# A change to a kernel

A Trainium2 kernel in raw Bass. Each change is traced through the code before it is run; then its result is given, and at the end why.

## The inputs

The reference program's inputs, by name, type and shape:

~~~text
x: float32 [8, 256, 144]
cond_1152: float32 [8, 144]
L0_cond_W_qkv: float32 [144, 432]
L0_cond_b_qkv: float32 [432]
L0_cond_W_proj: float32 [144, 144]
L0_cond_b_proj: float32 [144]
L0_cond_W_fc1: float32 [144, 576]
L0_cond_b_fc1: float32 [576]
L0_cond_W_fc2: float32 [576, 144]
L0_cond_b_fc2: float32 [144]
L0_cond_W_ada: float32 [144, 864]
L0_cond_b_ada: float32 [864]
L1_cond_P: float32 [144, 64]
L1_cond_W: float32 [2016, 144]
L1_cond_b: float32 [2016]
~~~

## The kernel

This version passes the check below. Parts that the changes do not touch are left out, as marked.

~~~python
from contextlib import ExitStack
import concourse.bass as bass
from concourse import mybir
F32 = mybir.dt.float32
BF16 = mybir.dt.bfloat16
ACT = mybir.ActivationFunctionType
ALU = mybir.AluOpType
AX = mybir.AxisListType
def cond_seq_program(nc, x, cond, w_qkv, b_qkv, w_proj, b_proj, w_fc1, b_fc1, w_fc2, b_fc2,
                     w_ada, b_ada, p_mat, w_rot, b_rot, out):
    B, L, C = x.shape
    H = 16
    D = C // H
    FF = w_fc1.shape[1]
    R = p_mat.shape[1]
    NV = w_rot.shape[0]
    LT = L // 128
    NT = B * LT
    CB = C - 128
    QC = 96
    NQ = 2 * C // QC
    FC = FF // 128
    FL = FF - 128 * FC
    G = H // 4
    H2 = H // 2
    SR = 6 * CB + 3
    KS = 6 * D
# ... lines 28 to 30 left out
    BP = B // 2
# ... lines 32 to 41 left out
    with ctx:
        def sb(name, shape, dt=F32):
            return ctx.enter_context(nc.sbuf_tensor(name, shape, dt))
# ... lines 45 to 53 left out
        half_i = sb("half_i", [2 * R, BP, R])
        below = sb("below", [R, R])
        onesb = sb("onesb", [3 * H2 * 2, L], BF16)
        wqkv_a = sb("wqkv_a", [128, 3 * C])
        wqkv_b = sb("wqkv_b", [CB + 1, 3 * C])
        wqk_a = sb("wqk_a", [128, 2 * C])
        wqkv_r = sb("wqkv_r", [SR, 3 * C], BF16)
        wfc1_r = sb("wfc1_r", [SR, FF], BF16)
        wqk_r = sb("wqk_r", [SR, 2 * C], BF16)
# ... lines 63 to 72 stand in the diff
        pbm = sb("pbm", [CB, R])
        wr = sb("wr", [VP, VR, C])
        wrT_a = sb("wrT_a", [128, NV])
        late = sb("late", [128, B * L])
        wrT_b = late[0:CB + 1, 0:NV]
# ... lines 78 to 94 left out
        aa = sb("aa", [2 * R, BP, 2, R])
        a2 = sb("a2", [2 * R, BP, R])
        q0 = sb("q0", [2 * R, BP, R])
# ... lines 98 to 104 stand in the diff
        pT = sb("pT", [R, C])
        qtu = sb("qtu", [R, C])
        qsq = sb("qsq", [R, C])
# ... lines 108 to 114 stand in the diff
        srow = sb("srow", [R, R])
        sdia = sb("sdia", [R, R])
        scol = sb("scol", [R, 1])
        ss = sb("ss", [2 * R, R])
        xin = sb("xin", [128, NT, C])
# ... lines 120 to 132 left out
        hTa = sb("hTa", [128, 2, L])
        hTr = sb("hTr", [SR, 2, L], BF16)
        qk32 = sb("qk32", [QC, NQ, L])
        qkr = sb("qkr", [QC, NQ, L])
        parts = sb("parts", [QC, 3, NQ, L], BF16)
# ... lines 138 to 145 left out
        wqk_b = pex[0:CB + 1, 2, :, :].rearrange("p j l -> p (j l)")[:, 0:2 * C]
        oT = sb("oT", [128, 2, G, L])
# ... lines 148 to 159 stand in the diff
        m4 = pb("m4", [128, 512])
        m7 = pb("m7", [128, 512])
        shared = {4: m4, 5: pst[1][:, 0:2, :].rearrange("p a l -> p (a l)"),
                  6: pst[1][:, 2:4, :].rearrange("p a l -> p (a l)"), 7: m7}
        st_bank = [pst[0][:, 2 * i:2 * i + 2, :].rearrange("p a l -> p (a l)") for i in range(2)]
        S = {}
        def s(name):
            if name not in S:
                S[name] = sem(name)
            return S[name]
        place = {}
        count = {4: 0, 5: 0, 6: 0, 7: 0}
        def claim(pe, bank, name, b):
            k = count[bank]
            count[bank] += 1
            place[name, b] = bank, k
            if k:
                pe.wait_ge(s(f"bank{bank}_drained"), k)
            return shared[bank]
        def filled(ins, name, b):
            ins.then_inc(s(f"bank{place[name, b][0]}_filled"), 1)
        def await_fill(eng, name, b):
            bank, k = place[name, b]
            eng.wait_ge(s(f"bank{bank}_filled"), k + 1)
            return shared[bank]
        def drained(ins, name, b):
            ins.then_inc(s(f"bank{place[name, b][0]}_drained"), 1)
        def await_drain(eng, name, b):
            bank, k = place[name, b]
            eng.wait_ge(s(f"bank{bank}_drained"), k + 1)
# ... lines 190 to 215 left out
        def _(pe):
            mm = nc.tensor.matmul
            tr = nc.tensor.transpose
            def project(o, a, b, wa, wb):
                mm(o, a, wa, start=True, stop=False)
                return mm(o, b, wb, start=False, stop=True)
# ... lines 222 to 269 left out
            def modulation_rests():
                pe.wait_ge(s("own_ready"), 2)
                mm(st_bank[0][:, :], ones[:, :], own[:, :, :, :].rearrange("a b i c -> a (b i c)"), start=True, stop=True).then_inc(s("msr_filled"), 1)
# ... lines 273 to 281 left out
            def entries(bank):
                await_drain(pe, "wrT", 6)
                await_drain(pe, "wrT", 7)
# ... lines 285 to 300 left out
            def times_square(bank):
                pe.wait_ge(s("qq_ready"), 2)
                m = claim(pe, bank, "e0", 0)
                for p in range(BP):
                    for e in range(2):
                        for half in (slice(0, R), slice(R, 2 * R)):
                            at = (2 * p + e) * R
                            last = mm(m[half, at:at + R], a2[half, p, :], qq[half, p, e, :], start=True, stop=True)
                filled(last, "e0", 0)
            def square(n, bank):
                pe.wait_ge(s("ef_ready"), n + 1)
                m = claim(pe, bank, "square", n)
                for p in range(BP):
                    for e in range(2):
                        for half in (slice(0, R), slice(R, 2 * R)):
                            at = (2 * p + e) * R
                            last = mm(m[half, at:at + R], ef[half, p, 1 - e, :], ef[half, p, e, :], start=True, stop=True)
                filled(last, "square", n)
            def rotate_basis(i, bank):
# ... lines 320 to 326 stand in the diff
                pe.wait_ge(s("normed"), n + 1)
                if n < 2:
                    if n:
                        pe.wait_ge(s("hTf_ready"), n)
                    for lt in range(LT):
                        last = tr(ps[1][0:CB, 128 * lt:128 * lt + 128], hb[:, n % 2, lt, 128:C], ident[:, :])
# ... lines 333 to 335 left out
                if n < 2:
                    filled(last, "hT", n)
# ... lines 338 to 341 left out
                filled(last, "hT", n)
            def qk(name, chunks, b, bank, part=None):
                if part in (None, 0):
                    await_drain(pe, "hT", b)
                    claim(pe, bank, name, b)
                    if b < 2:
                        pe.wait_ge(s("hTf_ready"), b + 1)
                m = shared[bank]
                for c in chunks:
                    cols = slice(QC * c, QC * c + QC)
                    if b < 2:
                        last = project(m[0:QC, (c % 2) * L:(c % 2) * L + L], wqk_a[:, cols], wqk_b[:, cols], hTa[:, b % 2, :], hTf[:, b, :])
                        continue
                    last = project(m[0:QC, (c % 2) * L:(c % 2) * L + L], wqk_a[:, cols], wqk_r[:, cols], hTa[:, b % 2, :], hTr[:, b % 2, :])
                if part in (None, 1):
                    filled(last, name, b)
            def values(b, bank):
                m = claim(pe, bank, "values", b)
                for lt in range(LT):
                    rows = slice(128 * lt, 128 * lt + 128)
                    if b < 2:
                        last = project(m[:, C * lt:C * lt + C], hTa[:, b % 2, rows], hTf[:, b, rows], wqkv_a[:, 2 * C:3 * C], wqkv_b[:, 2 * C:3 * C])
                        continue
                    last = project(m[:, C * lt:C * lt + C], hTa[:, b % 2, rows], hTr[:, b % 2, rows], wqkv_a[:, 2 * C:3 * C], wqkv_r[:, 2 * C:3 * C])
                filled(last, "values", b)
            def maxima(b, n):
                g, lt = divmod(n, LT)
                if n == 0:
# ... lines 370 to 374 left out
                for i in range(2):
                    for e in range(2):
                        ins = mm(ps[e][:, L * i:L * i + L], qs[64 * e:64 * e + KS, b % 3, 2 * g + i, 128 * lt:128 * lt + 128],
                                 ks[64 * e:64 * e + KS, b % 3, 2 * g + i, :], start=True, stop=True)
                        if i == 1:
                            ins.then_inc(s(f"max{e}_filled"), 1)
            def shift(b, hf, bank):
                pe.wait_ge(s("shift_ready"), 2 * b + hf + 1)
                m = claim(pe, bank, f"nmT{hf}", b)
# ... lines 384 to 409 left out
            def by_token(t, lt, bank):
                await_drain(pe, "oT3", t)
# ... lines 412 to 425 left out
            def projection(t, bank):
                await_drain(pe, "oc", t)
                m = claim(pe, bank, "proj", t)
                for lt in range(LT):
                    rows = slice(128 * lt, 128 * lt + 128)
# ... lines 431 to 497 left out
            mm(m4[0:R, 0:R], pbm[:, :], pbm[:, :], start=False, stop=True).then_inc(s("gram_filled"), 1)
            tr(ps[0][0:R, 0:128], pa[:, :], ident[:, :])
            tr(ps[0][0:R, 128:C], pbm[:, :], ident[0:CB, 0:CB]).then_inc(s("pT_filled"), 1)
# ... lines 501 to 530 left out
            pe.wait_ge(s("pT_ready"), 1)
            for t in range(-1, B):
# ... lines 533 to 548 stand in the diff
                m = claim(pe, 6, "x2T", b)
                filled(two_chunks(m, xin[:, LT * b:LT * b + LT, :]), "x2T", b)
            def down_projection(b, lt):
                if lt == 0:
# ... lines 553 to 574 stand in the diff
                pe.wait_ge(s(f"max{i}_done"), NS * B)
            for t in range(-1, B + 1):
# ... lines 577 to 583 stand in the diff
                    by_token(B - 1, 0, 6)
# ... lines 585 to 591 stand in the diff
                    chain(mlp_steps(t, 2))
                if real(t - 1):
# ... lines 594 to 608 left out
                if t >= 0 and real(t + 2):
# ... lines 610 to 620 stand in the diff
            def then(ins):
                steps[0] += 1
                ins.then_inc(s("dve_step"), 1)
                dve.wait_ge(s("dve_step"), steps[0])
            def eliminate(k):
                dve.wait_ge(s("g_row"), k + 1)
                then(nc.vector.reciprocal(gp[:, 0:1], m4[0:R, 0:1]))
                then(nc.vector.scalar_tensor_tensor(out=gp[:, 1:2], in0=gm[:, k:k + 1], scalar=gp[:, 0:1], in1=below[:, k:k + 1], op0=ALU.mult, op1=ALU.mult))
                nc.vector.scalar_tensor_tensor(out=gm[:, k + 1:k + R + 1], in0=m4[0:R, 1:R + 1], scalar=gp[:, 1:2], in1=gm[:, k + 1:k + R + 1],
                                               op0=ALU.mult, op1=ALU.add).then_inc(s("g_ready"), 1)
                dve.wait_ge(s("g_ready"), k + 2)
            def basis(i):
                if i == 0:
                    dve.wait_ge(s("linvT_filled"), 1)
                    nc.vector.tensor_copy(linvT[:, :], m4[0:R, 0:R]).then_inc(s("linvT_ready"), 1)
                elif i == 1:
                    dve.wait_ge(s("qtu_filled"), 1)
                    then(nc.vector.tensor_copy(qtu[:, :], m4[0:R, 0:C]))
                    then(nc.vector.tensor_tensor(qsq[:, :], qtu[:, :], qtu[:, :], ALU.mult))
                    nc.vector.tensor_reduce(qn[:, 0:1], qsq[:, :], AX.X, ALU.add).then_inc(s("qn_ready"), 1)
                elif i == N_BASIS - 2:
                    dve.wait_ge(s("qn_root"), 1)
                    nc.vector.tensor_scalar(qt[:, :], qtu[:, :], qn[:, 4:5], None, ALU.mult).then_inc(s("qt_ready"), 1)
# ... lines 644 to 650 stand in the diff
            def reflect(k):
                row = m4[0:R, 0:R - k]
# ... lines 653 to 659 left out
                nc.vector.scalar_tensor_tensor(out=qst[:, k + 1:R], in0=row[:, 1:R - k], scalar=piv[:, 1:2], in1=qst[:, k + 1:R],
                                               op0=ALU.mult, op1=ALU.add).then_inc(s("sign_ready"), 1)
# ... lines 662 to 681 left out
            def normalised():
                dve.wait_ge(s("dev0_ready"), 1)
                for lt in range(LT):
                    ins = nc.vector.tensor_scalar(hb[:, 0, lt, :], xin[:, lt, :], negmu[:, lt:lt + 1], rstd[:, lt:lt + 1], ALU.add, ALU.mult)
                ins.then_inc(s("normed"), 1)
            def modulation_columns():
                dve.wait_ge(s("adaT_filled"), 1)
                dve.wait_ge(s("one_more_ready"), 2)
                nc.vector.tensor_tensor(adaT[:, :, :].rearrange("p i b -> p (i b)"), st_bank[1][:, 0:4 * B],
                                        one_more[:, :, :].rearrange("p i b -> p (i b)"), ALU.add).then_inc(s("adaT_ready"), 1)
                nc.vector.tensor_tensor(adaTr[:, :, :].rearrange("p i b -> p (i b)"), st_bank[1][0:CB, 4 * B:6 * B],
                                        one_more[0:CB, 0:2, :].rearrange("p i b -> p (i b)"), ALU.add).then_inc(s("adaT_ready"), 1)
            def last_channels(n):
# ... lines 695 to 697 left out
                nc.vector.tensor_scalar(hTf[0:CB, n, :], ps[1][0:CB, 0:L], adaTr[:, 1, n:n + 1], adaTr[:, 0, n:n + 1], ALU.mult, ALU.add).then_inc(s("hTf_ready"), 1)
# ... lines 699 to 723 left out
            def statistics(tiles, name):
                for t in tiles:
                    ins = nc.vector.bn_stats(bst[:, t, :], xin[:, t, :])
                then(ins)
                for t in tiles:
                    ins = nc.vector.bn_aggr(mv[:, t, :], bst[:, t, :])
                ins.then_inc(s(name), 1)
            def generator():
                m = await_fill(dve, "upT", 0)
                mb = m[0:R, :].rearrange("p (b n) -> p b n", n=R)
                then(nc.vector.tensor_tensor(q0[0:R, :, :], up[:, 0:BP, :], mb[:, 0:BP, :], ALU.subtract))
                ins = nc.vector.tensor_tensor(q0[R:2 * R, :, :], up[:, BP:B, :], mb[:, BP:B, :], ALU.subtract)
                drained(ins, "upT", 0)
                await_drain(dve, "upT", 0)
                for i in range(2):
                    nc.vector.tensor_scalar(aa[:, :, i, :], q0[:, :, :], (-1.0) ** i * 2.0 ** -SQUARINGS, None, ALU.mult).then_inc(s("aa_ready"), 1)
            def polynomial():
                m = await_fill(dve, "a2", 0)
                dve.wait_ge(s("aa_ready"), 2)
                dve.wait_ge(s("half_ready"), 3)
                ins = nc.vector.tensor_copy(a2[:, :, :], m[:, 0:BP * R].rearrange("p (b n) -> p b n", n=R))
                drained(ins, "a2", 0)
                await_drain(dve, "a2", 0)
                then(nc.vector.scalar_tensor_tensor(out=q0[:, :, :], in0=a2[:, :, :], scalar=1.0 / 24, in1=half_i[:, :, :], op0=ALU.mult, op1=ALU.add))
                for i in range(2):
                    nc.vector.scalar_tensor_tensor(out=qq[:, :, i, :], in0=aa[:, :, i, :], scalar=1.0 / 6, in1=q0[:, :, :],
                                                   op0=ALU.mult, op1=ALU.add).then_inc(s("qq_ready"), 1)
            ef_flat = ef[:, :, :, :].rearrange("p b e n -> p (b e n)")
            def exponential_of_scaled():
                m = await_fill(dve, "e0", 0)
                ins = nc.vector.tensor_tensor(ef_flat, m[:, :], aa[:, :, :, :].rearrange("p b e n -> p (b e n)"), ALU.add)
                drained(ins, "e0", 0)
                await_drain(dve, "e0", 0)
                dve.sem_inc(s("ef_ready"), 1)
            def squared(n):
                m = await_fill(dve, "square", n)
                ins = nc.vector.scalar_tensor_tensor(out=ef_flat, in0=ef_flat, scalar=2.0, in1=m[:, :], op0=ALU.mult, op1=ALU.add)
                drained(ins, "square", n)
                await_drain(dve, "square", n)
                dve.sem_inc(s("ef_ready"), 1)
            def signs():
# ... lines 765 to 768 left out
                then(nc.vector.tensor_reduce(scol[:, :], sdia[:, :], AX.X, ALU.add))
                then(nc.vector.tensor_scalar(ss[0:R, :], srow[:, :], scol[:, 0:1], None, ALU.mult))
                then(nc.vector.tensor_copy(ss[R:2 * R, :], ss[0:R, :]))
            def signed_exponential():
                for e in range(2):
                    half = slice(R * e, R * e + R)
                    nc.vector.tensor_tensor(efs[:, BP * e:BP * e + BP, :], ef[half, :, 1, :], ss[half, :].unsqueeze(1).to_broadcast([R, BP, R]),
                                            ALU.mult).then_inc(s("efs_ready"), 1)
# ... lines 777 to 783 stand in the diff
            def maximum(b, n, e):
                g, lt = divmod(n, LT)
# ... lines 786 to 788 left out
                nc.vector.tensor_reduce(nm[:, lt, e, 2 * g:2 * g + 2], ps[e][:, :].rearrange("p (h l) -> p h l", h=2),
                                        AX.X, ALU.max, negate=True).then_inc(s(f"max{e}_done"), 1)
            def shift(b, hf):
                for e in range(2):
                    dve.wait_ge(s(f"max{e}_done"), NS * b + 4 * hf + 4)
                if b:
                    await_fill(dve, f"nmT{hf}", b - 1)
# ... lines 796 to 798 left out
            def by_token(t, lt):
                mh = await_fill(dve, f"tt{lt}", t)[:, :].rearrange("p (h e) -> p h e", e=32)
                then(nc.vector.reciprocal(rden[:, lt, :], mh[:, :, D]))
                if t and lt == 0:
                    await_fill(dve, "oc", t - 1)
                ins = nc.vector.tensor_tensor(otok[:, lt, 0:C].rearrange("p (h d) -> p h d", d=D), mh[:, :, 0:D],
                                              rden[:, lt, :].unsqueeze(2).to_broadcast([128, H, D]), ALU.mult)
                drained(ins, f"tt{lt}", t)
            def gated(name, b, which, to):
                m = await_fill(dve, name, b)
# ... lines 809 to 812 left out
                ins = nc.vector.tensor_tensor(to, m[:, 0:LT * C].rearrange("p (t c) -> p t c", t=LT),
                                              gates[:, which, b:b + 1, :].to_broadcast([128, LT, C]), ALU.mult)
                drained(ins, name, b)
# ... lines 816 to 818 left out
            def turn_a(t):
                for n in range(NS):
# ... lines 821 to 841 left out
                    if n == 2 and t == 1:
                        await_fill(dve, "wrT", 6)
                        await_fill(dve, "wrT", 7)
# ... lines 845 to 855 left out
            nc.vector.tensor_copy(gm[:, 0:R], m4[0:R, 0:R]).then_inc(s("g_ready"), 1)
            dve.wait_ge(s("g_ready"), 1)
            for k in range(PROLOGUE_STEPS):
# ... lines 859 to 871 left out
                if k == 4:
                    rest_of("qk2", 0, 2, 1)
                    dve.wait_ge(s("pT_filled"), 1)
                    nc.vector.tensor_copy(pT[:, :], ps[0][0:R, 0:C]).then_inc(s("pT_ready"), 1)
# ... lines 876 to 885 left out
            rest_of("qk01", 1, 0, 2)
# ... lines 887 to 893 stand in the diff
            mlp_statistics(B - 2)
# ... lines 895 to 907 left out
            signs()
# ... lines 909 to 918 stand in the diff
            nc.scalar.activation(cexp[:, :], csb[:, :], ACT.Exp, scale=-1.0).then_inc(s("cexp_ready"), 1)
            act.dma_start(wqkv_a[:, :], w_qkv[0:128, :]).then_inc(s("wqkva_loaded"), 16)
# ... lines 921 to 923 left out
            nc.scalar.copy(siluT_a[:, :], st_bank[1][:, 0:B]).then_inc(s("siluT_ready"), 1)
            nc.scalar.copy(siluT_b[:, :], st_bank[1][0:CB + 1, B:2 * B]).then_inc(s("siluT_ready"), 1)
            def by_dimension(dst, src, done):
                for k in range(2):
                    for e in range(2):
                        nc.scalar.copy(dst[:, C * k:C * k + C].rearrange("p (d x) -> p d x", x=H)[:, :, H2 * e:H2 * e + H2],
                                       src[:, C * k:C * k + C].rearrange("p (h x) -> p x h", x=2 * D)[:, D * e:D * e + D, :]).then_inc(s(done), 1)
            act.wait_ge(s("wqkva_loaded"), 16)
            by_dimension(wqk_a, wqkv_a, "wqk_ready")
            act.wait_ge(s("ada_filled"), 1)
            for i in range(2):
                n = 6 * C // 4
                nc.scalar.copy(ada[:, n * i:n * i + n], st_bank[0][32 * i:32 * i + B, 0:n]).then_inc(s("ada_copied"), 1)
            def wrT(j):
                m = await_fill(act, "wrT", j)
                i, b = divmod(j, 2)
                dst, k = (wrT_b, CB) if b else (wrT_a, 128)
                drained(nc.scalar.copy(dst[0:k, :].rearrange("k (p r) -> k r p", r=VR)[:, 4 * i:4 * i + 4, :],
                                       m[0:k, 0:4 * VP].rearrange("k (r p) -> k r p", p=VP)), "wrT", j)
            def v_quarters():
                m = await_fill(act, "v", 0)
                for i in range(4):
                    ins = nc.scalar.copy(vsb[:, 1 + 504 * i:505 + 504 * i], m[32 * i:32 * i + B, 0:504])
                drained(ins, "v", 0)
            def high_part(name, b, c0, n):
                m = await_fill(act, name, b)
                if b:
                    act.wait_ge(s("part0_written"), 16 * b)
                both = m[0:QC, 0:n * L].rearrange("p (c l) -> p c l", c=n)
                nc.scalar.copy(parts[:, 0, c0:c0 + n, :], both).then_inc(s("hi_ready"), 1)
# ... lines 954 to 957 left out
            def evac_hT(n):
                m = await_fill(act, "hT", n)
# ... lines 960 to 965 stand in the diff
                    act.wait_ge(s("fc1_filled"), n - B - 1)
                ins = nc.scalar.activation(hTa[:, n % 2, :], m[:, 0:L], ACT.Identity, bias=adaT[:, 2 * which, b:b + 1], scale=adaT[:, 2 * which + 1, b:b + 1])
                if n < 2:
                    drained(ins, "hT", n)
                    return
                drained(nc.scalar.copy(hTr[:, n % 2, :], m[0:SR, L:L + L // 2].bitcast(BF16)), "hT", n)
            def evac_qk(name, b, c0, n):
                m = await_fill(act, name, b)
# ... lines 974 to 977 left out
                both = m[0:QC, 0:n * L].rearrange("p (c l) -> p c l", c=n)
                nc.scalar.copy(qk32[:, c0:c0 + n, :], both).then_inc(s("qk_kept"), 1)
                drained(nc.scalar.copy(parts[:, 0, c0:c0 + n, :], both), name, b)
            def evac_values(b):
                m = await_fill(act, "values", b)
                if b == 0:
                    act.wait_ge(s("ve_zeroed"), 2)
                if b >= 3:
                    await_fill(act, "oT3", b - 3)
                ins = nc.scalar.copy(ve[:, b % 3, :, :, 0:D], m[:, 0:LT * C].rearrange("p (t h d) -> p t h d", t=LT, d=D))
                drained(ins, "values", b)
                await_drain(act, "values", b)
                act.sem_inc(s("values_used"), 1)
            def exp(t, n):
                u = NS * t + n
                act.wait_ge(s("scores_filled"), u + 1)
                if n % 2 == 0 and u >= 4:
                    before = u // 2 - 2
                    await_fill(act, f"oT{before % G}", before // G)
                nc.scalar.activation(pex[:, n % 4, :, :], pst[0][:, :, :], ACT.Exp, scale=ATT_SCALE).then_inc(s("exp_done"), 1)
            def evac_oT(t, g):
                m = await_fill(act, f"oT{g}", t)
                if g == 0 and t >= 2:
                    await_fill(act, "tt1", t - 2)
                drained(nc.scalar.copy(oT[:, t % 2, g, :], m[:, 0:L]), f"oT{g}", t)
            def shift(b, hf):
                m = await_fill(act, f"nmT{hf}", b)
                if b:
                    act.wait_ge(s("shift_loaded"), 64 * (b - 1) + 32 * hf + 32)
                drained(nc.scalar.copy(nmT[:, hf, :], m[0:2 * H2, 0:L // 2].bitcast(BF16)), f"nmT{hf}", b)
            def channels(t):
                m = await_fill(act, "oc", t)
# ... lines 1010 to 1016 stand in the diff
                        exp(t, n)
# ... lines 1018 to 1057 left out
            nc.scalar.copy(msr[:, :, :, :].rearrange("p b i c -> p (b i c)"), st_bank[0][:, :]).then_inc(s("msr_ready"), 1)
# ... lines 1059 to 1061 left out
            by_dimension(wqk_r, wqkv_r, "wqk_stacked")
# ... lines 1063 to 1065 left out
            def gelu(b):
                act.wait_ge(s("fc1_filled"), b + 1)
# ... lines 1068 to 1074 stand in the diff
                if t == 0:
                    channels(B - 1)
                if real(t + 1):
                    gelu(t + 1)
# ... lines 1079 to 1087 stand in the diff
        def _(sp):
# ... lines 1089 to 1092 left out
            sp.dma_start(xin[:, 0:4, :], xv[:, 0:4, :]).then_inc(s("x0_loaded"), 16)
# ... lines 1094 to 1100 left out
            sp.dma_start(xin[:, 4:NT, :], xv[:, 4:NT, :]).then_inc(s("x1_loaded"), 16)
            sp.dma_start(wr[:, :, :], w_rot.rearrange("(p r) k -> p r k", r=VR)).then_inc(s("wr_loaded"), 16)
            sp.dma_start(wrT_b[CB:CB + 1, :], b_rot.rearrange("(a n) -> a n", a=1)).then_inc(s("wr_loaded"), 16)
            sp.dma_start(wfc1_a[:, :], w_fc1[0:128, :]).then_inc(s("mlp_loaded"), 16)
# ... lines 1105 to 1112 stand in the diff
                    sp.dma_start(dst[CB * i:CB * i + CB, :], wpart[0:CB, part, at:at + n]).then_inc(s(name), 16)
                sp.dma_start(dst[6 * CB:SR, :], wpart[CB:CB + 1, :, at:at + n]).then_inc(s(name), 16)
            stack_weights(wqkv_r, 0, 3 * C, "wstack_loaded", 4)
# ... lines 1116 to 1118 left out
            def parts_out(b):
# ... lines 1120 to 1123 left out
                else:
                    await_drain(sp, "qk01", b)
                    await_drain(sp, "qk2", b)
                sp.dma_start(scr_qk[0].rearrange("(c p) n -> p c n", p=QC), parts[:, 0, :, :]).then_inc(s("part0_written"), 16)
                for i, name in ((1, "mid_ready"), (2, "low_ready")):
                    sp.wait_ge(s(name), b + 1)
                    sp.dma_start(scr_qk[i].rearrange("(c p) n -> p c n", p=QC), parts[:, i, :, :]).then_inc(s(f"part{i}_written"), 16)
# ... lines 1131 to 1138 left out
            def shift(b, hf):
                await_drain(sp, f"nmT{hf}", b)
# ... lines 1141 to 1156 left out
            for t in range(-1, B):
# ... lines 1158 to 1160 left out
                if real(t):
                    shift(t, 1)
# ... lines 1163 to 1168 stand in the diff
                if t == 1:
                    sp.wait_ge(s("up_zeroed"), 1)
                    await_drain(sp, "v", 0)
# ... lines 1172 to 1184 left out
                if t == 0:
                    sp.wait_ge(s("ada_written"), 16)
                    for i, at in enumerate((2, 5)):
# ... lines 1188 to 1196 stand in the diff
            steps = [0]
            def then(ins):
                steps[0] += 1
                ins.then_inc(s("pool_step"), 1)
# ... lines 1201 to 1206 left out
            def weight_parts(n, w, name, count, cols):
                pool.wait_ge(s(name), count)
                done = 4 * n
                nc.gpsimd.tensor_copy(wpart[:, 0, cols], w[:, :]).then_inc(s("wpart_ready"), 1)
                pool.wait_ge(s("wpart_ready"), done + 1)
                nc.gpsimd.tensor_tensor(wrest[:, cols], w[:, :], wpart[:, 0, cols], ALU.subtract).then_inc(s("wpart_ready"), 1)
                pool.wait_ge(s("wpart_ready"), done + 2)
                nc.gpsimd.tensor_copy(wpart[:, 1, cols], wrest[:, cols]).then_inc(s("wpart_ready"), 1)
                pool.wait_ge(s("wpart_ready"), done + 3)
                nc.gpsimd.tensor_tensor(wpart[:, 2, cols], wrest[:, cols], wpart[:, 1, cols], ALU.subtract).then_inc(s("wpart_ready"), 1)
# ... lines 1217 to 1226 left out
            def normalise(n):
                b, which, slot = n % B, n // B, n % 2
                if n >= 2:
                    await_fill(pool, "hT", n - 2)
                for lt in range(LT):
                    i = LT * b + lt
                    ins = nc.gpsimd.tensor_scalar(hb[:, slot, lt, :], xin[:, i, :], negmu[:, i:i + 1], rstd[:, i:i + 1], ALU.add, ALU.mult)
                ins.then_inc(s("normed"), 1)
# ... lines 1235 to 1270 left out
            def added(name, b, to, done):
                await_drain(pool, name, b)
                xb = xin[:, LT * b:LT * b + LT, :]
                nc.gpsimd.tensor_tensor(xb, xb, to, ALU.add).then_inc(s(done), 1)
# ... lines 1275 to 1308 left out
            weight_parts(0, wqkv_b, "wqkvb_loaded", 32, slice(0, 3 * C))
            nc.gpsimd.tensor_copy(identb[:, :], ident[:, :]).then_inc(s("identb_ready"), 1)
            pool.wait_ge(s("mv_ready"), 2)
            deviations(slice(2, 4))
            normalise(1)
            pool.wait_ge(s("mv_ready"), 6)
            deviations(slice(4, NT))
            normalise(2)
            nc.gpsimd.memset(up[:, :, :], 0.0).then_inc(s("up_zeroed"), 1)
            nc.gpsimd.memset(half_i[:, :, :], 0.0).then_inc(s("half_ready"), 1)
            for i in range(2):
# ... lines 1320 to 1325 stand in the diff
                if t >= 0 and t + 3 < B + 2:
                    normalise(t + 3)
# ... lines 1328 to 1331 left out
                if t == BASIS_TURN:
                    basis_norms()
# ... lines 1334 to 1340 stand in the diff
                    pool.wait_ge(s("up_loaded"), 16 * (R // 2))
                    nc.gpsimd.affine_select(out=up[:, :, :], in_=up[:, :, :], compare_op=ALU.is_gt, fill=0.0, base=0,
# ... lines 1343 to 1372 left out
~~~

## The check

Each version is built for the chip and then run in the instruction-level simulator with its race detector on. The run must end, and the outputs must be finite and agree with the reference within bounds. A version can fail by a data race, a semaphore race, a deadlock, NaN or inf, wrong values, a read of memory that it has not written, or a refusal by the build. The simulator fills memory that was never written with NaN and refuses most reads of bytes that still belong to an earlier tile. The race detector takes semaphore waits and drains, with what follows from them, as order. Queue order serves between TensorE's matmuls and transposes, except in the row-tile case below; on another engine it does not order a compute instruction's write after an earlier compute instruction's read, whatever the distance. It also counts as data races, when nothing orders them, two engines on one PSUM bank and 32-partition quadrant, reads included; two matmuls from different row tiles of one tiling mode into one bank and quadrant; and two Pool instructions in which different Q7 cores both read or both write the same 16 partitions, the cores being counted from each operand's start partition. A wait on an engine's compute instruction covers its earlier compute instructions. Most reads of SBUF or PSUM bytes last written under another tensor's name are refused, padding included.

## Change 1, to the kernel above

~~~diff
--- before.py
+++ after.py
@@ -63,10 +63,10 @@
         wpart = sb("wpart", [CB + 1, 3, 3 * C + FF], BF16)
         wrest = sb("wrest", [CB + 1, 3 * C + FF])
         wp_a = sb("wp_a", [128, C])
-        wp_b = sb("wp_b", [CB + 1, C])
+        wp_b = sb("wp_b", [128, C])
         wfc1_a = sb("wfc1_a", [128, FF])
         wfc1_b = sb("wfc1_b", [CB + 1, FF])
-        wfc2 = sb("wfc2", [128, FC + 1, C])
+        wfc2 = sb("wfc2", [128, FC + 2, C])
         wada_a = sb("wada_a", [128, 6 * C])
         wada_b = sb("wada_b", [CB + 1, 6 * C])
         pa = sb("pa", [128, R])
@@ -98,7 +98,7 @@
         qq = sb("qq", [2 * R, BP, 2, R])
         ef = sb("ef", [2 * R, BP, 2, R])
         efs = sb("efs", [R, B, R])
-        fq = sb("fq", [R, B, C])
+        fq = sb("fq", [2 * R, B, C])
         gm = sb("gm", [R, 2 * R + 1])
         gp = sb("gp", [R, 2])
         linvT = sb("linvT", [R, R])
@@ -108,7 +108,7 @@
         qn = sb("qn", [R, 8])
         qt = sb("qt", [R, C])
         qa = sb("qa", [128, R])
-        qb = sb("qb", [CB, R])
+        qb = sb("qb", [128, R])
         qst = sb("qst", [R, R])
         piv = sb("piv", [R, 2])
         pm = sb("pm", [R, R])
@@ -148,12 +148,12 @@
         rden = sb("rden", [128, LT, H])
         otok = sb("otok", [128, LT, C + 1])
         oTa = sb("oTa", [128, L])
-        oTb = sb("oTb", [CB + 1, L])
+        oTb = sb("oTb", [128, L])
         res = sb("res", [128, LT, C])
         gT = sb("gT", [128, 2, FC + 1, L])
         x2Ta = sb("x2Ta", [128, L])
-        x2Tb = sb("x2Tb", [CB, L])
-        zT = late[0:R, :].rearrange("p (b l) -> p b l", l=L)
+        x2Tb = sb("x2Tb", [128, L])
+        zT = late[:, 0:B * 128].rearrange("p (b l) -> p b l", l=128)
         res2 = sb("res2", [128, LT, C])
         ps = [pb(f"ps{i}", [128, 512]) for i in range(2)]
         pst = [pb(f"pst{i}", [128, 4, L]) for i in range(2)]
@@ -320,7 +320,8 @@
                 pe.wait_ge(s("efs_ready"), 2)
                 m = claim(pe, bank, "fq", i)
                 for j, b in enumerate(range(3 * i, min(3 * i + 3, B))):
-                    last = mm(m[0:R, C * j:C * j + C], efs[:, b, :], qt[:, :], start=True, stop=True)
+                    for half in (slice(0, R), slice(R, 2 * R)):
+                        last = mm(m[half, C * j:C * j + C], efs[:, b, :], qt[:, :], start=True, stop=True)
                 filled(last, "fq", i)
             def transpose_h(n, bank):
                 m = claim(pe, bank, "hT", n)
@@ -533,16 +534,23 @@
                 if t == 1:
                     pe.wait_ge(s("wp_loaded"), 48)
                 turn_a(t)
-            def up_projection(b, chunks):
-                if chunks[0] == 0:
+            def up_projection(b, half):
+                if half == 0:
                     await_drain(pe, "hT", B + b)
                     if b:
                         pe.wait_ge(s("gelu_done"), b)
-                for c in chunks:
-                    o = pst[0][:, c, :] if c < FC else ps[0][0:FL, 0:L]
-                    cols = slice(128 * c, min(128 * c + 128, FF))
-                    last = project(o, wfc1_a[:, cols], wfc1_r[:, cols], hTa[:, b % 2, :], hTr[:, b % 2, :])
-                if chunks[-1] == FC:
+                h, hs = hTa[:, b % 2, :], hTr[:, b % 2, :]
+                for c in (half, 2 + half):
+                    mm(pst[0][:, c, :], wfc1_a[:, 128 * c:128 * c + 128], h, start=True, stop=False)
+                if half:
+                    for lt in range(LT):
+                        mm(ps[0][64 * lt:64 * lt + FL, 0:128], wfc1_a[:, 128 * FC:FF], h[:, 128 * lt:128 * lt + 128], start=True, stop=False)
+                for c in (half, 2 + half):
+                    last = mm(pst[0][:, c, :], wfc1_r[:, 128 * c:128 * c + 128], hs, start=False, stop=True)
+                if half:
+                    for lt in range(LT):
+                        last = mm(ps[0][64 * lt:64 * lt + FL, 0:128], wfc1_r[:, 128 * FC:FF], hs[:, 128 * lt:128 * lt + 128], start=False, stop=True)
+                if half:
                     last.then_inc(s("fc1_filled"), 1)
             def x2_channels(b):
                 pe.wait_ge(s("x2_ready"), b + 1)
@@ -553,22 +561,27 @@
                     pe.wait_ge(s("gelu_done"), b + 1)
                     claim(pe, 7, "fc2", b)
                 for c in range(FC + 1):
-                    k = 128 if c < FC else FL + 1
-                    last = mm(m7[:, C * lt:C * lt + C], gT[0:k, b % 2, c, 128 * lt:128 * lt + 128], wfc2[0:k, c, :], start=(c == 0), stop=(c == FC))
+                    last = mm(m7[:, C * lt:C * lt + C], gT[:, b % 2, c, 128 * lt:128 * lt + 128], wfc2[:, c + lt * (c == FC), :], start=(c == 0), stop=(c == FC))
                 if lt == LT - 1:
                     filled(last, "fc2", b)
             def coordinates(b):
                 await_drain(pe, "x2T", b)
                 m = claim(pe, 6, "z", b)
-                filled(project(m[0:R, 0:L], qa[:, :], qb[:, :], x2Ta[:, :], x2Tb[:, :]), "z", b)
-            def rotation(b, bank):
-                m = claim(pe, bank, "w", b)
                 for lt in range(LT):
-                    last = mm(m[:, C * lt:C * lt + C], zT[:, b, 128 * lt:128 * lt + 128], fq[:, b, :], start=True, stop=True)
-                filled(last, "w", b)
-            pe.wait_ge(s("mlp_loaded"), 96)
+                    mm(m[R * lt:R * lt + R, 0:128], qa[:, :], x2Ta[:, 128 * lt:128 * lt + 128], start=True, stop=False)
+                for lt in range(LT):
+                    last = mm(m[R * lt:R * lt + R, 0:128], qb[:, :], x2Tb[:, 128 * lt:128 * lt + 128], start=False, stop=True)
+                filled(last, "z", b)
+            def rotation(p, banks):
+                m = [claim(pe, banks[lt], f"w{lt}", p) for lt in range(LT)]
+                for i in range(2):
+                    for lt in range(LT):
+                        half = slice(R * lt, R * lt + R)
+                        ins = mm(m[lt][:, C * i:C * i + C], zT[half, 2 * p + i, :], fq[half, 2 * p + i, :], start=True, stop=True)
+                        if i == 1:
+                            filled(ins, f"w{lt}", p)
+            pe.wait_ge(s("mlp_loaded"), 128)
             pe.wait_ge(s("wfc1_stacked"), 7 * 16)
-            pe.wait_ge(s("gT_one"), 1)
             weighted(B - 1, G - 1, 7)
             pe.wait_ge(s("exp_done"), NS * B)
             for i in range(2):
@@ -577,7 +590,7 @@
                 if t >= 0:
                     chain(mlp_steps(t, 0))
                 if real(t + 1):
-                    up_projection(t + 1, range(0, 2))
+                    up_projection(t + 1, 0)
                 if t >= 0:
                     chain(mlp_steps(t, 1))
                 if t == -1:
@@ -585,7 +598,7 @@
                 if t == 0:
                     channels(B - 1, 6)
                 if real(t + 1):
-                    up_projection(t + 1, range(2, FC + 1))
+                    up_projection(t + 1, 1)
                 if t == -1:
                     by_token(B - 1, 1, 5)
                 if t >= 0:
@@ -610,11 +623,10 @@
                     transpose_h(B + t + 2, 5)
             for i in range(3):
                 rotate_basis(i, 5 + i)
-            for b in range(B):
-                if b == 0:
-                    pe.wait_ge(s("fq_ready"), 3)
-                    await_drain(pe, "z", B - 1)
-                rotation(b, 5 + b % 3)
+            pe.wait_ge(s("fq_ready"), 3)
+            await_drain(pe, "z", B - 1)
+            for p in range(BP):
+                rotation(p, (5 + 2 * p % 3, 5 + (2 * p + 1) % 3))
         @block.vector
         def _(dve):
             steps = [0]
@@ -644,7 +656,8 @@
                 elif i == N_BASIS - 1:
                     dve.wait_ge(s("q_filled"), 1)
                     then(nc.vector.tensor_copy(qa[:, :], m4[:, 0:R]))
-                    nc.vector.tensor_copy(qb[:, :], m4[0:CB, R:2 * R]).then_inc(s("q_ready"), 1)
+                    dve.wait_ge(s("padded"), 8)
+                    nc.vector.tensor_copy(qb[0:CB, :], m4[0:CB, R:2 * R]).then_inc(s("q_ready"), 1)
                     nc.vector.scalar_tensor_tensor(out=qst[:, :], in0=qa[0:R, :], scalar=0.5, in1=half_i[0:R, 0, :],
                                                    op0=ALU.mult, op1=ALU.add).then_inc(s("sign_ready"), 1)
                     dve.wait_ge(s("sign_ready"), 1)
@@ -777,7 +790,7 @@
             def rotated_basis(i):
                 m = await_fill(dve, "fq", i)
                 n = min(3, B - 3 * i)
-                ins = nc.vector.tensor_copy(fq[:, 3 * i:3 * i + n, :], m[0:R, 0:n * C].rearrange("p (b n) -> p b n", n=C))
+                ins = nc.vector.tensor_copy(fq[:, 3 * i:3 * i + n, :], m[:, 0:n * C].rearrange("p (b n) -> p b n", n=C))
                 drained(ins, "fq", i)
                 await_drain(dve, "fq", i)
                 dve.sem_inc(s("fq_ready"), 1)
@@ -887,7 +900,6 @@
             split(1)
             for t in range(-1, B):
                 turn_a(t)
-            nc.vector.memset(gT[FL:FL + 1, :, FC, :], 1.0).then_inc(s("gT_one"), 1)
             gated("proj", B - 2, 0, res[:, :, :])
             for lt in range(LT):
                 by_token(B - 1, lt)
@@ -909,10 +921,11 @@
             signed_exponential()
             for i in range(3):
                 rotated_basis(i)
-            for b in range(B):
-                m = await_fill(dve, "w", b)
-                xb = xin[:, LT * b:LT * b + LT, :]
-                drained(nc.vector.tensor_tensor(xb, m[:, 0:LT * C].rearrange("p (t c) -> p t c", t=LT), xb, ALU.add), "w", b)
+            for p in range(BP):
+                for lt in range(LT):
+                    m = await_fill(dve, f"w{lt}", p)
+                    xb = xin[:, 2 * LT * p:2 * LT * p + 2 * LT, :].rearrange("p (b t) c -> p b t c", t=LT)[:, :, lt, :]
+                    drained(nc.vector.tensor_tensor(xb, m[:, 0:2 * C].rearrange("p (b c) -> p b c", b=2), xb, ALU.add), f"w{lt}", p)
         @block.scalar
         def _(act):
             act.wait_ge(s("cond_loaded"), 16)
@@ -960,6 +973,8 @@
                 b, which = n % B, n // B
                 if which == 0:
                     act.wait_ge(s("adaT_ready"), 2)
+                if n == 2:
+                    act.wait_ge(s("padded"), 8)
                 if 2 <= n < B + 2:
                     await_fill(act, "values", n - 2)
                 elif n >= B + 2:
@@ -1010,7 +1025,7 @@
                 if t:
                     await_fill(act, "proj", t - 1)
                 nc.scalar.copy(oTa[:, :], m[:, 0:L])
-                drained(nc.scalar.copy(oTb[:, :], m[0:CB + 1, L:2 * L]), "oc", t)
+                drained(nc.scalar.copy(oTb[0:CB + 1, :], m[0:CB + 1, L:2 * L]), "oc", t)
             def turn_a(t):
                 for n in range(NS):
                     if real(t):
@@ -1068,7 +1083,10 @@
                 if b >= 2:
                     await_fill(act, "fc2", b - 2)
                 nc.scalar.activation(gT[:, b % 2, 0:FC, :], pst[0][:, :, :], ACT.Gelu_apprx_tanh)
-                nc.scalar.activation(gT[0:FL, b % 2, FC, :], ps[0][0:FL, 0:L], ACT.Gelu_apprx_tanh).then_inc(s("gelu_done"), 1)
+                for lt in range(LT):
+                    half = slice(64 * lt, 64 * lt + FL)
+                    ins = nc.scalar.activation(gT[half, b % 2, FC, 128 * lt:128 * lt + 128], ps[0][half, 0:128], ACT.Gelu_apprx_tanh)
+                ins.then_inc(s("gelu_done"), 1)
             evac_oT(B - 1, G - 1)
             gelu(0)
             for t in range(0, B + 1):
@@ -1079,9 +1097,9 @@
                 if real(t - 1):
                     m = await_fill(act, "x2T", t - 1)
                     nc.scalar.copy(x2Ta[:, :], m[:, 0:L])
-                    drained(nc.scalar.copy(x2Tb[:, :], m[0:CB, L:2 * L]), "x2T", t - 1)
+                    drained(nc.scalar.copy(x2Tb[0:CB, :], m[0:CB, L:2 * L]), "x2T", t - 1)
                     m = await_fill(act, "z", t - 1)
-                    drained(nc.scalar.copy(zT[:, t - 1, :], m[0:R, 0:L]), "z", t - 1)
+                    drained(nc.scalar.copy(zT[:, t - 1, :], m[:, 0:128]), "z", t - 1)
                 if real(t + 2):
                     evac_hT(B + t + 2)
         @block.sync
@@ -1105,8 +1123,8 @@
             sp.dma_start(wfc1_b[0:CB, :], w_fc1[128:C, :]).then_inc(s("mlp_loaded"), 16)
             sp.dma_start(wfc1_b[CB:CB + 1, :], b_fc1.rearrange("(a n) -> a n", a=1)).then_inc(s("mlp_loaded"), 16)
             sp.dma_start(wfc2[:, 0:FC, :], w_fc2[0:128 * FC, :].rearrange("(c p) n -> p c n", p=128)).then_inc(s("mlp_loaded"), 16)
-            sp.dma_start(wfc2[0:FL, FC, :], w_fc2[128 * FC:FF, :]).then_inc(s("mlp_loaded"), 16)
-            sp.dma_start(wfc2[FL:FL + 1, FC, :], b_fc2.rearrange("(a n) -> a n", a=1)).then_inc(s("mlp_loaded"), 16)
+            for lt in range(LT):
+                sp.dma_start(wfc2[64 * lt:64 * lt + FL, FC + lt, :], w_fc2[128 * FC:FF, :]).then_inc(s("mlp_loaded"), 16)
             def stack_weights(dst, at, n, name, ready):
                 sp.wait_ge(s("wpart_ready"), ready)
                 for i, part in enumerate((0, 1, 2, 0, 1, 0)):
@@ -1163,6 +1181,9 @@
                 if t >= 0 and real(t + 2):
                     stack(t + 2)
                 if t == 0:
+                    sp.wait_ge(s("padded"), 8)
+                    for lt in range(LT):
+                        sp.dma_start(wfc2[64 - 64 * lt:65 - 64 * lt, FC + lt, :], b_fc2.rearrange("(a n) -> a n", a=1)).then_inc(s("mlp_loaded"), 16)
                     sp.dma_start(wp_a[:, :], w_proj[0:128, :]).then_inc(s("wp_loaded"), 16)
                     sp.dma_start(wp_b[0:CB, :], w_proj[128:C, :]).then_inc(s("wp_loaded"), 16)
                     sp.dma_start(wp_b[CB:CB + 1, :], b_proj.rearrange("(a n) -> a n", a=1)).then_inc(s("wp_loaded"), 16)
@@ -1188,9 +1209,11 @@
                         sp.dma_start(gates[:, i, :, :], scr_ada[:, at * C:at * C + C].partition_broadcast(128)).then_inc(s("gates_loaded"), 16)
                 if t == 2:
                     stack_weights(wfc1_r, 3 * C, FF, "wfc1_stacked", 8)
-            for b in range(B):
-                await_drain(sp, "w", b)
-                sp.dma_start(out[b].rearrange("(t p) c -> p t c", p=128), xin[:, LT * b:LT * b + LT, :]).then_inc(s("out_written"), 16)
+            for p in range(BP):
+                await_drain(sp, "w0", p)
+                await_drain(sp, "w1", p)
+                for b in (2 * p, 2 * p + 1):
+                    sp.dma_start(out[b].rearrange("(t p) c -> p t c", p=128), xin[:, LT * b:LT * b + LT, :]).then_inc(s("out_written"), 16)
             sp.wait_ge(s("out_written"), 16 * B)
         @block.gpsimd
         def _(pool):
@@ -1320,6 +1343,15 @@
                 pool.wait_ge(s("half_ready"), i + 1)
                 nc.gpsimd.affine_select(out=half_i[:, :, :], in_=half_i[:, :, :], compare_op=ALU.not_equal, fill=0.5, base=-R * i,
                                         pattern=[[0, BP], [-1, R]], channel_multiplier=1).then_inc(s("half_ready"), 1)
+            for pad in (oTb, wp_b, x2Tb, qb):
+                nc.gpsimd.memset(pad[:, :], 0.0).then_inc(s("padded"), 1)
+            for lt in range(LT):
+                half = slice(64 - 64 * lt, 128 - 64 * lt)
+                pool.wait_ge(s("padded"), 4 + 2 * lt)
+                nc.gpsimd.memset(wfc2[half, FC + lt, :], 0.0).then_inc(s("padded"), 1)
+                pool.wait_ge(s("padded"), 5 + 2 * lt)
+                nc.gpsimd.memset(gT[half, :, FC, 128 * lt:128 * lt + 128], 1.0).then_inc(s("padded"), 1)
+            pool.wait_ge(s("padded"), 8)
             for t in range(-1, B):
                 if t > 0:
                     shift(t, 1)
@@ -1334,7 +1366,7 @@
                 if real(t - 2):
                     mlp_deviations(t - 2)
                 if t == 2:
-                    weight_parts(1, wfc1_b, "mlp_loaded", 96, slice(3 * C, 3 * C + FF))
+                    weight_parts(1, wfc1_b, "mlp_loaded", 128, slice(3 * C, 3 * C + FF))
                 if real(t + 3):
                     split(t + 3)
                 if t == 2:
~~~

### Trace

**Step 1. The diff in order.**
- Buffers: `wp_b`, `oTb`, `x2Tb` and `qb` go to 128 partitions. `wfc2` gains one block. `fq` goes to 2R partitions. `zT` becomes `late[:, 0:B*128]`.
- `rotate_basis`: each product is written to both partition halves.
- `up_projection(b, half)`: chunk order becomes (0,2) then (1,3). The FL chunk is split over the halves of `ps[0]`.
- `down_projection`: K=128 for the last chunk, with `wfc2[:, c + lt * (c == FC), :]`.
- `coordinates`: z is split over two halves. `rotation(p, banks)` handles two batches and two banks.
- Waits: `mlp_loaded` 96 becomes 128, and `gT_one` is removed.
- Vector: a wait on `padded`, partial `qb`, full `fq` copy, no gT memset, paired adds.
- Scalar: a wait on `padded`, partial copies, split gelu, full zT copy.
- Sync: two tail loads, two late bias loads, paired output stores.
- Pool: eight memsets counted on `padded`; `weight_parts(1, ...)` waits for 128.

**Step 2. Sizes.** In `exponential_of_scaled`, `ef_flat` (BP·2·R) matches a 512-column bank. `transpose_h` and the `[2R, ...]` tensors, with the 504·4 = 2016 entries of `v`, give R=64, BP=4, B=8. SR = 6·CB+3 ≤ 128 and QC=96 fit C=144, so CB=16 and SR=99. The four pst chunks give FC=4. FL=64 (FF=576) fits the halves `64 * lt`. L=256 and LT=2. SBUF growth is 576 bytes per partition, from `wfc2` alone, since a row count costs no partition bytes.

**Step 3. Pool memsets.** Do Q7 cores collide? `oTb, wp_b, x2Tb, qb` all start at partition 0, so each core keeps its partitions. lt=0 takes partitions 64:128, where core 0 would write what core 4 wrote. `pool.wait_ge(s("padded"), 4)` stands before it and covers earlier Pool work too. The gT memset waits for 5. lt=1 waits for 6, then writes partitions 0:64, and its gT memset waits for 7. The final wait is 8. There are exactly eight increments, all from Pool, so each threshold is met by one set only. None of these depends on another engine, so no cycle starts here.

**Step 4. Pads against the real writers.** `wp_b` is loaded at sp t=0 after `sp.wait_ge(s("padded"), 8)`, and PE waits `wp_loaded` 48. `qb[0:CB, :]` is copied after the Vector wait for 8, and `q_ready` follows it.

For `oTb`, `x2Tb` and `gT` the guard is `if n == 2: act.wait_ge(s("padded"), 8)` in `evac_hT`. Is it before `channels(0)` on that queue? Those calls sit in lines left out. `evac_hT(2)` itself waits only for values 0, while `channels(B - 1)` is issued after the attention turns, so channels lags its batch by a turn. The printed lines are consistent with the guard coming first. `x2Tb` and `gT` are written in the last loop, well after n=2.

Could the wait block? Pool passes `normalise(2)`, which needs hT 0 and `msr_ready`, and then pads, whereas hT 2 itself needs `normed` 3 from that same normalise. No cycle.

**Step 5. `mlp_loaded`.** Early loads: `wfc1_a`, two of `wfc1_b`, `wfc2[:, 0:FC]`, two tails, which is 6·16 = 96. The late biases add 32, giving 128. Both printed waits ask for 128, the total. Sync issues the biases at t=0, before its t=2 wait on `stack_weights(wfc1_r, ...)`, and Pool asks at its t=2. `stack(2)` comes before the biases at t=0 and needs `split(2)`, which Pool does at t=-1. The chain goes forward.

**Step 6. Last MLP chunk.** For lt=0, gelu writes gT partitions 0:64, columns 0:128, and ones are in 64:128. `wfc2[:, 4]` holds weights in rows 0:64, the bias in row 64 and zeros in 65:128. For lt=1, gelu writes 64:128, columns 128:256; ones are in 0:64. `wfc2[:, 5]` holds weights in 64:128, the bias in row 0 and zeros in 1:64. Every byte read is written and the sum has one bias. The ones survive, as no gelu touches them. `gelu_done` carries the pads' order to PE.

**Step 7. Up projection accumulation.** pst[0] has chunks 0,1 in one bank and 2,3 in the next. Half 0 opens groups 0 and 2, in different banks, and closes both. Half 1 opens 1 and 3, clearing bits of finished chunks only; the Trainium skill's PSUM page says `first_mm` clears bits, not data. The two `ps[0]` groups are at partitions 0:64 and 64:128, separate quadrants, so their open groups do not disturb each other. K is 128 and 99, both a full row tile.

Half 0 now reaches the second bank earlier than before. Readers of it: for b=0, `exp_done` NS*B has passed; for b>0, `gelu_done` b, whose increment comes after the whole pst[0] read. `fc1_filled` is on the last matmul of half 1, so the hTa reuse wait still covers all reads.

**Step 8. Coordinates and basis.** z opens groups in quadrants 0-1 and 2-3 of bank 6 and closes both with K=128; `x2Tb` and `qb` pad rows are zeros, so no NaN product. `zT[:, b, :]` receives all 128 rows. Its overlap with `wrT_b` is in one tensor, `late`, and those reads were PE work long before; the Scalar copy follows a later z fill. Whether a left-out line uses `late` otherwise is not shown. `fq`: 3·144 = 432 columns, both halves written, then copied whole.

**Step 9. Rotation.** Do row tiles meet in one bank? lt=0 runs on rows 0:64 and lt=1 on 64:128, into `m[lt]`. Banks: p=0 (5,6); p=1 (7,5); p=2 (6,7); p=3 (5,6). Each pair differs. Bank 5 passes from row tile 0 at p=0 to row tile 64 at p=1, but `claim` waits for its drain, which follows the Vector read after `filled`. Columns for i=0,1 are 0:144 and 144:288, each a finished group. Fill for w0 is on the lt=0, i=1 matmul, the same row tile as its i=0.

Vector drains in the order p, lt, matching each bank's claim order: bank 5 fq0, w0/0, w1/1, w0/3; bank 6 fq1, w1/0, w0/2, w1/3; bank 7 fq2, w0/1, w1/2. Claims wait only on earlier drains, so there is no deadlock.

**Step 10. Final adds and stores.** For p=1, lt=1, `xb` is tiles 5 and 7, and PSUM holds batches 2 and 3 for that token half: shapes [128,2,144] agree. Only one input is in PSUM. The store of both batches waits for w0 and w1 of that p. Earlier Pool updates of `xin` reach here through `x2_ready`, x2T, z and the wait on z's drain.

**Step 11. Removed lines.** `gT_one` loses its increment and its only printed wait together. The old `w` name is replaced at all three users. Partition starts are 0 or 64, legal for Scalar and TensorE.

**Step 12. Weighing.** No failure was followed to its end. The riskiest access is the Pool write of `oTb` pads against Scalar's first `oTb` copy, closed by `if n == 2: act.wait_ge(s("padded"), 8)` provided the unseen turn order holds; the row-tiled reuse of banks 5 to 7 is closed by `claim`. The forecast is a pass, with residual doubt over left-out users of the reshaped buffers.

Verdict before the run: it passes the check (chance of passing: 86 in 100).

### Result

The version passed the check. It also gave the right result on a Trainium2 chip.

## Why change 1 passed

A near version failed with a data race:

~~~text
RaceCondition: Serialization hazard (Pool instruction with Q7 core 4 writing SBUF partitions 64-79 then Pool instruction with Q7 core 0 writing SBUF partitions 64-79): the earlier instruction is Pool instruction #72 and engine Pool is only synchronized with Pool instructions through #67 when the current instruction issues; two Q7 cores both reading, or both writing, the same 16 SBUF partitions at the same time can corrupt data and hang the Pool engine (seen on trn2 hardware). Make the Pool engine wait for the earlier instruction's completion before it issues the current one.
Earlier instruction:
[cut]
~~~

From that version to this one (the hunks that bear on the fault; 3 others are left out):

~~~diff
--- before.py
+++ after.py
@@ -664,5 +657,5 @@
                     dve.wait_ge(s("q_filled"), 1)
                     then(nc.vector.tensor_copy(qa[:, :], m4[:, 0:R]))
-                    dve.wait_ge(s("padded"), 7)
+                    dve.wait_ge(s("padded"), 8)
                     nc.vector.tensor_copy(qb[0:CB, :], m4[0:CB, R:2 * R]).then_inc(s("q_ready"), 1)
                     nc.vector.scalar_tensor_tensor(out=qst[:, :], in0=qa[0:R, :], scalar=0.5, in1=half_i[0:R, 0, :],
@@ -982,5 +975,5 @@
                     act.wait_ge(s("adaT_ready"), 2)
                 if n == 2:
-                    act.wait_ge(s("padded"), 7)
+                    act.wait_ge(s("padded"), 8)
                 if 2 <= n < B + 2:
                     await_fill(act, "values", n - 2)
@@ -1189,5 +1182,5 @@
                     stack(t + 2)
                 if t == 0:
-                    sp.wait_ge(s("padded"), 7)
+                    sp.wait_ge(s("padded"), 8)
                     for lt in range(LT):
                         sp.dma_start(wfc2[64 - 64 * lt:65 - 64 * lt, FC + lt, :], b_fc2.rearrange("(a n) -> a n", a=1)).then_inc(s("mlp_loaded"), 16)
@@ -1351,13 +1344,13 @@
                 nc.gpsimd.affine_select(out=half_i[:, :, :], in_=half_i[:, :, :], compare_op=ALU.not_equal, fill=0.5, base=-R * i,
                                         pattern=[[0, BP], [-1, R]], channel_multiplier=1).then_inc(s("half_ready"), 1)
-            nc.gpsimd.memset(oTb[:, :], 0.0).then_inc(s("padded"), 1)
-            nc.gpsimd.memset(wp_b[:, :], 0.0).then_inc(s("padded"), 1)
-            nc.gpsimd.memset(x2Tb[:, :], 0.0).then_inc(s("padded"), 1)
-            nc.gpsimd.memset(qb[:, :], 0.0).then_inc(s("padded"), 1)
+            for pad in (oTb, wp_b, x2Tb, qb):
+                nc.gpsimd.memset(pad[:, :], 0.0).then_inc(s("padded"), 1)
             for lt in range(LT):
                 half = slice(64 - 64 * lt, 128 - 64 * lt)
+                pool.wait_ge(s("padded"), 4 + 2 * lt)
                 nc.gpsimd.memset(wfc2[half, FC + lt, :], 0.0).then_inc(s("padded"), 1)
-                ins = nc.gpsimd.memset(gT[half, :, FC, 128 * lt:128 * lt + 128], 1.0)
-            ins.then_inc(s("padded"), 1)
+                pool.wait_ge(s("padded"), 5 + 2 * lt)
+                nc.gpsimd.memset(gT[half, :, FC, 128 * lt:128 * lt + 128], 1.0).then_inc(s("padded"), 1)
+            pool.wait_ge(s("padded"), 8)
             for t in range(-1, B):
                 if t > 0:
~~~

The easiest place to break was the switch of Pool start partition. The memsets of `oTb, wp_b, x2Tb, qb` start at partition 0, so Q7 core 4 writes partitions 64-79. For lt=0, `half` is 64:128, so the `wfc2` memset starts at 64 and core 0 writes those same partitions. The rule comes from the check and the message: two cores must not both write the same 16 partitions at once, even in different tensors.

`pool.wait_ge(s("padded"), 4 + 2 * lt)` keeps it right: at lt=0 it waits for 4, the count of the four memsets before it. Pool issue order alone would not do, as the Trainium skill's GPSIMD page says consecutive Pool instructions are no barrier between cores.

The near version had no Pool wait in this block, and its message names core 4 then core 0 on 64-79, with Pool synchronized only through #67 when #72 was the earlier instruction. The pair is likely one of the four full memsets, then the `wfc2` one; the operand text is cut.

The way back to start 0 falls inside the block: at lt=1 `half` is 0:64, and the wait for 6 before it covers both memsets that start at 64. The closing `pool.wait_ge(s("padded"), 8)` covers the last gT memset as well. The separate gT increments raise the total from 7 to 8, so the other engines' waits move to 8.

The trace in hindsight. The forecast was right. Step 3 decided it: it names core 0 against core 4 on partitions 64:128 and the wait for 4 that separates them, which is the near version's failure. Step 12 instead ranked the `oTb` pads as riskiest.

Step 4 is false where it says "`evac_hT(2)` itself waits only for values 0": the printed code also waits for the hT 2 fill, `adaT_ready` 2 and `padded` 8. It is also inexact where it puts the gT writes in the last loop, since `gelu(0)` is printed just before that loop.

Steps 4, 5 and 8 rested partly on left-out lines: the turn order before the first `oTb` copy, the body of `stack`, and the earlier PE reads of `wrT_b` in `late`. The pass settles the first and third for the simulator's race check, and shows that no deadlock came of the second. The bank lists in step 9 recount correctly.

To carry over. When added Pool instructions change start partition from 0 to 64, check for a Pool wait on the earlier instructions' completion before the change and before the return, even if the tensors differ.
